# A change to a kernel

A Trainium2 kernel in raw Bass. Each change is traced through the code before it is run; then its result is given, and at the end why.

## The inputs

From the reference program:

~~~python
kernel_name = 'mk_dlrm_tower_d1_rec_r8_f4e223'
~~~

The reference program's inputs, by name, type and shape:

~~~text
r_dense_features: float32 [512, 128]
ids: int32 [512, 26]
tbl_0: float32 [1000, 128]
tbl_1: float32 [1250, 128]
tbl_2: float32 [1000, 128]
tbl_3: float32 [125000, 128]
tbl_4: float32 [1000, 128]
tbl_5: float32 [12500, 128]
tbl_6: float32 [1000, 128]
tbl_7: float32 [1000, 128]
tbl_8: float32 [1000, 128]
tbl_9: float32 [1000, 128]
tbl_10: float32 [1250, 128]
tbl_11: float32 [1000, 128]
tbl_12: float32 [1000, 128]
tbl_13: float32 [1250, 128]
tbl_14: float32 [1000, 128]
tbl_15: float32 [12500, 128]
tbl_16: float32 [12500, 128]
tbl_17: float32 [1250, 128]
tbl_18: float32 [12500, 128]
tbl_19: float32 [1000, 128]
tbl_20: float32 [1250, 128]
tbl_21: float32 [1250, 128]
tbl_22: float32 [1250, 128]
tbl_23: float32 [1250, 128]
tbl_24: float32 [1000, 128]
tbl_25: float32 [12500, 128]
W_top1: float32 [607, 512]
b_top1: float32 [512]
W_top2: float32 [512, 256]
b_top2: float32 [256]
W_top3: float32 [256, 1]
~~~

## The kernel

This version passes the check below.

~~~python
from contextlib import ExitStack
import concourse.bass as bass
from concourse import mybir
F32 = mybir.dt.float32
F32R = mybir.dt.float32r
I16 = mybir.dt.int16
I32 = mybir.dt.int32
U32 = mybir.dt.uint32
ALU = mybir.AluOpType
ACT = mybir.ActivationFunctionType
P = 128
HOT = (0, 2, 4, 6, 7, 8, 9, 11, 12, 14, 19, 24)
FULL, SHORT = 104, 13
APART = 7
def diagonal_at(row, chunk, n):
    if row < FULL:
        return APART * row + 1 + chunk
    i = row - FULL
    return (n + 1) * i + (APART, APART + SHORT * (n + 1), 2 * APART)[chunk]
def cold_fields(F):
    return [f for f in range(F) if f not in HOT]
def dlrm_tower(nc, ids, hot_ids, dense, hot_tables, tables, w1_in, w2_in, vec_in, scratch, out):
    B, F = ids.shape
    D = dense.shape[0]
    N = F + 1
    T = B // P
    COLD = cold_fields(F)
    S = len(HOT)
    C = -(-tables[HOT[0]].shape[0] // P)
    H1, H2 = w1_in.shape[2], w2_in.shape[2]
    O1, O2 = H1 // P, H2 // P
    Q = 4
    G = P // Q
    NQ = N * Q
    R = FULL + SHORT
    assert D == P and T == 4 and N == 27 and H1 == B and O2 == 2
    assert S % 2 == 0 and all(-(-tables[f].shape[0] // P) == C for f in HOT)
    SPLITS = 4
    groups = [COLD[i:i + 4] for i in range(0, len(COLD), 4)]
    NG = len(groups)
    TABLES = 5
    RINGS = 3
    GANGS = 4
    SPAN = G // GANGS
    REPACKS = 4
    PAIRS = S // 2
    WHOLE = PAIRS - 2
    MIDDLE = B // 2
    halved = [(p, h) for h in (0, 1) for p in range(WHOLE, PAIRS)]
    picks = [(2 * p + i, c, None) for p in range(WHOLE) for c in range(C) for i in (0, 1)]
    picks += [(2 * p + i, c, h) for p, h in halved for c in range(C) for i in (0, 1)]
    used_at = {u: n + 1 for n, u in enumerate(picks)}
    in_rounds = [(2 * p, None) for p in range(WHOLE)] + [(2 * p, h) for p, h in halved]
    made = [(s, c, h) for s, h in in_rounds for c in range(C - (1 if s else 2))]
    made_at = {u: n + 1 for n, u in enumerate(made)}
    by_act = [(s, c, h) for s, h in in_rounds for c in range(C - (1 if s else 2), C)]
    act_at = {u: n + 1 for n, u in enumerate(by_act)}
    kept = [(s, None) for s in range(2 * WHOLE)] + [(2 * p + i, h) for p, h in halved for i in (0, 1)]
    kept_at = {u: n + 1 for n, u in enumerate(kept)}
    BEHIND = {(1, 3): 0, (1, 7): 1, (2, 7): 2, (3, 3): 3, (3, 7): 4, (4, 3): 5, (4, 7): 6, (5, 7): 7}
    EARLY = len(BEHIND)
    assert list(BEHIND.values()) == list(range(EARLY)) and EARLY == 2 * NG and PAIRS == 6 and S % SPLITS == 0
    PARTS = [4, 4] + [2] * (S - 2)
    lows = [(s, i) for i in range(4) for s in (0, 1)]
    lows += [(2 * p + s, i) for p in range(1, PAIRS) for i in range(2) for s in (0, 1)]
    low_at = {u: n + 1 for n, u in enumerate(lows)}
    LOW_BEHIND = {0: (0, 0, 2, 2, 3, 4, 5, 5)}
    LOW_BEHIND.update({p: (0, 1, 3, 4) for p in range(1, WHOLE - 1)})
    LOW_BEHIND.update({WHOLE - 1: (0, 1, 3, 4, 5, 6), WHOLE: (1, 2), WHOLE + 1: (2, 3, 4, 5)})
    LEAD = 4
    HALVES = 2
    IN_HALVES = 4
    highs = [(s, i) for p in range(IN_HALVES // 2) for i in range(HALVES) for s in (2 * p, 2 * p + 1)]
    highs += [(s, None) for s in range(IN_HALVES, S)]
    hi_at = {u: n + 1 for n, u in enumerate(highs)}
    WARM = 12
    IDS_FIRST = (2, 4, S)
    AHEAD = 3
    with ExitStack() as ctx:
        def sb(name, shape, dt):
            return ctx.enter_context(nc.sbuf_tensor(name, shape, dt))
        def ps(name, shape, dt):
            return ctx.enter_context(nc.psum_tensor(name, shape, dt))
        def sem(name):
            return ctx.enter_context(nc.semaphore(name))
        ids_i = sb("ids_i", [P, T, F], I32)
        ids_bc = sb("ids_bc", [P, S, B], I16)
        ident = sb("ident", [P, P], F32)
        row_of = sb("row_of", [P, C], F32)
        row_of_i = sb("row_of_i", [P, C], I32)
        dense_t = sb("dense_t", [P, B], F32)
        rows = sb("rows", [P, RINGS, len(COLD), D], F32)
        table = sb("table", [P, TABLES, C, D], F32)
        table_hi = sb("table_hi", [P, SPLITS, C, D], F32R)
        table_lo = sb("table_lo", [P, SPLITS, C, D], F32R)
        one_hot = sb("one_hot", [P, C, 2, B], F32R)
        vecs_t = sb("vecs_t", [P, T, G, N, Q], F32)
        gram_s = sb("gram_s", [P, 2, N, G], F32)
        pairs = sb("pairs", [R, 2, Q, 3 * G], F32)
        w1 = sb("w1", [P, 5, H1], F32)
        w2 = sb("w2", [P, O1, H2], F32)
        vec = sb("vec", [P, O1 + 2 * O2], F32)
        h1 = sb("h1", [P, 2, O1, P], F32)
        square = h1[:].rearrange("p t o b -> p t (o b)")
        h2 = sb("h2", [P, 2, O2, P], F32)
        y = sb("y", [1, P, T], F32)
        first_ids = ids_bc[0:2, 0, :]
        first_ids_f = one_hot[0:2, C - 1, 0, :]
        chosen = one_hot[0:2, C - 1, 1, 0:2 * P].rearrange("k (s p) -> k s p", s=2)
        turned = [ps(f"turned{i}", [P, 4, P], F32) for i in range(2)]
        gram = [ps(f"gram{i}", [P, 4 * P], F32) for i in range(GANGS)]
        acc = [ps(f"acc{i}", [P, B], F32) for i in range(2)]
        ids_landed = sem("ids_landed")
        hot_ids_landed = [sem(f"hot_ids_landed{i}") for i in range(len(IDS_FIRST))]
        table_landed = [sem(f"table_landed{s}") for s in range(S)]
        half_landed = [sem(f"half_landed{s}") for s in range(2)]
        dense_landed = sem("dense_landed")
        w1_landed = sem("w1_landed")
        rest_landed = sem("rest_landed")
        group_landed = [[sem(f"group_landed{t}_{j}") for j in range(NG)] for t in range(T)]
        ident_zero = sem("ident_zero")
        chosen_ready = sem("chosen_ready")
        first_ids_ready = sem("first_ids_ready")
        ids_spread = sem("ids_spread")
        ids_kept_act = sem("ids_kept_act")
        ids_kept_dve = sem("ids_kept_dve")
        ident_ready = sem("ident_ready")
        iota_ready = sem("iota_ready")
        rows_ready = sem("rows_ready")
        tried = sem("tried")
        hi_ready = sem("hi_ready")
        lo_ready = sem("lo_ready")
        hot_dve = sem("hot_dve")
        hot_square = sem("hot_square")
        hot_act = sem("hot_act")
        hot_used = sem("hot_used")
        hot_kept = sem("hot_kept")
        dense_kept = sem("dense_kept")
        group_turned = sem("group_turned")
        group_kept_act = sem("group_kept_act")
        group_kept_dve = sem("group_kept_dve")
        gram_ready = sem("gram_ready")
        moved_act = sem("moved_act")
        moved_dve = sem("moved_dve")
        written = [sem(f"written{t}") for t in range(T)]
        repacked = [sem(f"repacked{t}") for t in range(T)]
        w1_ready = sem("w1_ready")
        acc_ready = sem("acc_ready")
        acc_kept = sem("acc_kept")
        out_written = sem("out_written")
        def one(t):
            return [("one", t, o) for o in range(O1)]
        def rest(t):
            return [("two", t, 0), ("two", t, 1), ("three", t, 0)]
        work = []
        for k in range(0, 2 * GANGS, 2):
            work += [("pick", k // GANGS, 2 * (k % GANGS) + n) for n in range(4)]
            work += [("gram", k // GANGS, k % GANGS), ("gram", k // GANGS, k % GANGS + 1)]
        work += [("turn", 2, 0), ("turn", 2, 1), ("one", 0, 0), ("turn", 2, 2), ("one", 0, 1), ("turn", 2, 3), ("one", 0, 2)]
        work += [("gram", 2, 0), ("one", 0, 3), ("gram", 2, 1), ("two", 0, 0), ("gram", 2, 2), ("two", 0, 1), ("gram", 2, 3)]
        work += [("turn", 3, 0), ("three", 0, 0)] + one(1)
        work += [("turn", 3, 1), ("two", 1, 0), ("turn", 3, 2), ("two", 1, 1), ("turn", 3, 3), ("three", 1, 0)]
        work += [("gram", 3, 0), ("gram", 3, 1), ("one", 2, 0), ("gram", 3, 2), ("gram", 3, 3)] + one(2)[1:]
        work += [("dense", T - 1, o) for o in range(O1)] + rest(2)[:2] + one(3)[:1] + rest(2)[2:] + one(3)[1:] + rest(3)
        layers = [u for u in work if u[0] in ("one", "two", "three")]
        acc_number = {u: n for n, u in enumerate(layers)}
        in_turn = [u for u in layers if u[:2] != ("one", T - 1)]
        follows = {u: in_turn[n - 2] for n, u in enumerate(in_turn) if n >= 2}
        def layer_bank(kind, t, o):
            if (kind, t) == ("one", T - 1):
                return turned[o][:].rearrange("d k b -> d (k b)")[:, 0:P] if o < 2 else gram[o - 2][:, 0:P]
            return acc[in_turn.index((kind, t, o)) % 2][:, 0:P]
        def hot_bank(s, h):
            bank = turned[s % 2][:].rearrange("d k b -> d (k b)") if s // 2 % 2 == 0 else acc[s % 2][:]
            return bank if h is None else bank[:, 0:MIDDLE]
        def hot_columns(s, h):
            return slice(0, B) if h is None else slice(MIDDLE * (s // 2 % 2), MIDDLE * (s // 2 % 2) + MIDDLE)
        def hot_samples(h):
            return slice(0, B) if h is None else slice(MIDDLE * h, MIDDLE * (h + 1))
        def two_of_hots(s, c, h):
            return one_hot[:, c, :, hot_columns(s, h)]
        def one_of_hots(s, c, h):
            return one_hot[:, c, s % 2, hot_columns(s, h)]
        def place_before(s, h):
            if h is None:
                return (s - 2, None)
            return (s - 2 if s // 2 == WHOLE else s - 4, None) if h == 0 else (s, 0)
        def slots(t, first, count):
            return vecs_t[:, t, :, first:first + count, :].rearrange("d g n s -> d n g s")
        def group_bank(t, j):
            n = group_number(t, j)
            return gram[n % 4][:].rearrange("p (k b) -> p k b", k=4) if n < EARLY else turned[n % 2][:]
        def group_number(t, j):
            return NG * t + j
        def gram_bank(g):
            return gram[g % GANGS][:, 0:SPAN * N].rearrange("p (i m) -> p m i", m=N)
        def gram_place(g):
            t, k = divmod(g, GANGS)
            return gram_s[:, t % 2, :, SPAN * k:SPAN * k + SPAN]
        def load_hot_ids(queue, i):
            a, b = (0, *IDS_FIRST)[i:i + 2]
            src = hot_ids[a:b, :].rearrange("(o s) b -> o s b", o=1).to_broadcast([P, b - a, B])
            queue.dma_start(ids_bc[:, a:b, :], src).then_inc(hot_ids_landed[i], 16)
        def write(queue, t, samples):
            queue.wait_ge(moved_act, GANGS // 2 * (t + 1))
            queue.wait_ge(moved_dve, GANGS // 2 * (t + 1))
            for s in samples:
                queue.dma_start(scratch[t, s], gram_s[G * s:G * s + G, t % 2, :, :].rearrange("p m g -> p (m g)")
                                ).then_inc(written[t], 16)
        def every(t, apart, first, count, units):
            flat = scratch[t].rearrange("s n x -> s (n x)")[:, first * G:(first + apart * count) * G]
            return flat.rearrange("s (n x) -> n s x", n=count)[:, :, 0:units * G]
        def repack(queue, t, parts):
            queue.wait_ge(written[t], 16 * Q)
            if t >= 2:
                queue.wait_ge(acc_ready, acc_number["one", t - 2, O1 - 1] + 1)
            for part in parts:
                if part == 0:
                    to = pairs[0:FULL, t % 2, :, :]
                    src = every(t, APART, 1, FULL, 3)
                else:
                    c = part - 1
                    to = pairs[FULL:R, t % 2, :, c * G:c * G + G]
                    src = every(t, N + 1, diagonal_at(FULL, c, N), SHORT, 1)
                queue.dma_start(to, src).then_inc(repacked[t], 16)
        block = ctx.enter_context(nc.Block())
        @block.sync
        def _(sp):
            def load_table(s):
                if s >= TABLES:
                    sp.wait_ge(lo_ready, low_at[s - TABLES, PARTS[s - TABLES] - 1])
                sp.dma_start(table[:, s % TABLES, :, :],
                             hot_tables[:, s * C:(s + 1) * C, :]).then_inc(table_landed[s], 16)
            half = C // HALVES
            for s in (0, 1):
                sp.dma_start(table[:, s, 0:half, :], hot_tables[:, s * C:s * C + half, :]).then_inc(half_landed[s], 16)
            for s in (0, 1):
                sp.dma_start(table[:, s, half:C, :], hot_tables[:, s * C + half:s * C + C, :]).then_inc(table_landed[s], 16)
            for s in range(2, S):
                if s >= AHEAD:
                    sp.wait_ge(table_landed[s - AHEAD], 16)
                load_table(s)
                if s == 2:
                    load_hot_ids(sp, 1)
                if s == 3:
                    load_hot_ids(sp, 2)
                if s == 5:
                    sp.dma_start(dense_t[:], dense).then_inc(dense_landed, 16)
            sp.dma_start(w1[:], w1_in).then_inc(w1_landed, 16)
            sp.dma_start(w2[:], w2_in).then_inc(rest_landed, 16)
            sp.dma_start(vec[:], vec_in).then_inc(rest_landed, 16)
            for t in range(T):
                write(sp, t, (0, 1))
                repack(sp, t, (0, 1) if t == T - 1 else range(REPACKS))
            sp.wait_ge(acc_kept, len(layers))
            sp.dma_start(out.rearrange("(a b) o -> a (b o)", a=1),
                         y[:].rearrange("a p t -> a (p t)")).then_inc(out_written, 16)
            sp.wait_ge(out_written, 16)
        @block.gpsimd
        def _(pool):
            pool.memset(ident[:], 0.0).then_inc(ident_zero, 1)
            pool.iota(row_of_i[:], pattern=[[1, C]], base=0, channel_multiplier=C).then_inc(iota_ready, 1)
            pool.wait_ge(ident_zero, 1)
            pool.affine_select(out=ident[:], in_=ident[:], compare_op=ALU.not_equal, fill=1.0, base=0,
                               pattern=[[-1, P]], channel_multiplier=1).then_inc(ident_ready, 1)
            pool.wait_ge(ids_landed, 16)
            for t in range(T):
                for j, group in enumerate(groups):
                    if t >= RINGS:
                        pool.wait_ge(group_turned, group_number(t - RINGS, j) + 1)
                    for f in group:
                        pool.indirect_dma_start(
                            rows[:, t % RINGS, COLD.index(f), :], None, tables[f],
                            bass.IndirectOffsetOnAxis(ap=ids_i[:, t, f:f + 1].bitcast(U32), axis=0),
                        ).then_inc(group_landed[t][j], 16)
        @block.vector
        def _(dve):
            dve.wait_ge(iota_ready, 1)
            nc.vector.tensor_copy(row_of[:], row_of_i[:]).then_inc(rows_ready, 1)
            dve.wait_ge(rows_ready, 1)
            dve.wait_ge(ident_ready, 1)
            nc.vector.tensor_copy(chosen, ident[0:2, 0:2].rearrange("k (s o) -> k s o", o=1).to_broadcast([2, 2, P])
                                  ).then_inc(chosen_ready, 1)
            dve.wait_ge(hot_ids_landed[0], 16)
            nc.vector.tensor_copy(first_ids_f, first_ids).then_inc(first_ids_ready, 1)
            dve.wait_ge(ids_spread, 2)
            nc.vector.tensor_copy(ids_bc[:, 1, :], acc[1][:]).then_inc(ids_kept_dve, 1)
            def ids_there(s):
                if s == 0:
                    dve.wait_ge(ids_kept_act, 1)
                    dve.wait_ge(ids_kept_dve, 1)
                if s in IDS_FIRST:
                    dve.wait_ge(hot_ids_landed[(0, *IDS_FIRST).index(s)], 16)
            def one_hots_made(p, c, h):
                if p:
                    s, was = place_before(2 * p, h)
                    dve.wait_ge(hot_used, used_at[s + 1, c, was])
                nc.vector.tensor_scalar(two_of_hots(2 * p, c, h), ids_bc[:, 2 * p:2 * p + 2, hot_samples(h)], row_of[:, c:c + 1],
                                        None, ALU.is_equal).then_inc(hot_dve, 1)
            def low_part(s, i):
                if s < IN_HALVES:
                    dve.wait_ge(hi_ready, hi_at[s, i * HALVES // PARTS[s]])
                elif i == 0:
                    dve.wait_ge(hi_ready, hi_at[s, None])
                    if s >= SPLITS:
                        dve.wait_ge(hot_used, used_at[s - SPLITS, C - 1, None])
                cs = slice(i * C // PARTS[s], (i + 1) * C // PARTS[s])
                nc.vector.tensor_tensor(table_lo[:, s % SPLITS, cs, :], table[:, s % TABLES, cs, :],
                                        table_hi[:, s % SPLITS, cs, :], ALU.subtract).then_inc(lo_ready, 1)
            ahead = iter(lows)
            for p, h in [(p, None) for p in range(WHOLE)] + [(p, 0) for p in range(WHOLE, PAIRS)]:
                ids_there(2 * p)
                for c in range(C - 1):
                    if (2 * p, c, h) in made_at:
                        one_hots_made(p, c, h)
                    for _ in range(LOW_BEHIND[p].count(c)):
                        low_part(*next(ahead))
            def step_made(n):
                p, c = WHOLE + n // C, n % C
                if p < PAIRS and c < C - 1:
                    if n >= LEAD:
                        dve.wait_ge(hot_used, used_at[2 * (WHOLE + (n - LEAD) // C) + 1, (n - LEAD) % C, 1])
                    one_hots_made(p, c, 1)
            for n in range(LEAD):
                step_made(n)
            dve.wait_ge(w1_landed, 16)
            nc.vector.tensor_tensor(w1[:, 0, :], w1[:, 0, :], w1[:, 1, :], ALU.add).then_inc(w1_ready, 1)
            def layer_kept(kind, t, o):
                n = acc_number[kind, t, o]
                dve.wait_ge(acc_ready, n + 1)
                if n == 0:
                    dve.wait_ge(rest_landed, 32)
                if kind == "three":
                    last = nc.vector.tensor_copy(y[0:1, :, t].rearrange("a (g s) -> a s g", s=4),
                                                 layer_bank(kind, t, o)[0:1, :].rearrange("a (s g) -> a s g", s=4))
                else:
                    to, bias = (h1, o) if kind == "one" else (h2, O1 + o)
                    last = nc.vector.tensor_scalar(to[:, t % 2, o, :], layer_bank(kind, t, o), vec[:, bias:bias + 1], 0.0,
                                                   ALU.add, ALU.max)
                last.then_inc(acc_kept, 1)
            def group_kept(t, j):
                dve.wait_ge(group_turned, group_number(t, j) + 1)
                nc.vector.tensor_copy(slots(t, 1 + S + 4 * j, len(groups[j])),
                                      group_bank(t, j)[:, 0:len(groups[j]), :].rearrange("d n (g s) -> d n g s", s=Q)).then_inc(group_kept_dve, 1)
            def pairs_moved(t, k):
                g = GANGS * t + k
                dve.wait_ge(gram_ready, g + 1)
                if k == 1 and t >= 2:
                    dve.wait_ge(written[t - 2], 16 * Q)
                nc.vector.tensor_copy(gram_place(g), gram_bank(g)).then_inc(moved_dve, 1)
            for kind, t, i in work:
                if kind == "pick":
                    step_made(C * t + i + LEAD)
                elif kind == "turn":
                    group_kept(t, i)
                elif kind == "gram":
                    if i % 2:
                        pairs_moved(t, i)
                elif kind in ("one", "two", "three"):
                    layer_kept(kind, t, i)
        @block.scalar
        def _(act):
            act.dma_start(first_ids, hot_ids[0:2, :]).then_inc(hot_ids_landed[0], 16)
            act.dma_start(ids_i[:], ids.rearrange("(p t) f -> p t f", t=T)).then_inc(ids_landed, 16)
            act.wait_ge(ident_ready, 1)
            nc.scalar.activation(square[:, 0, 0:1], ident[:, 0:1], ACT.Square).then_inc(tried, 1)
            act.wait_ge(tried, 1)
            act.wait_ge(ids_spread, 1)
            nc.scalar.activation(ids_bc[:, 0, :], acc[0][:], ACT.Copy).then_inc(ids_kept_act, 1)
            def squared(s, h=None, c=C - 1):
                n = act_at[s, c, h]
                if n == 1:
                    act.wait_ge(rows_ready, 1)
                if n == 1:
                    act.wait_ge(ids_kept_act, 1)
                    act.wait_ge(ids_kept_dve, 1)
                if not h and s in IDS_FIRST:
                    act.wait_ge(hot_ids_landed[(0, *IDS_FIRST).index(s)], 16)
                if n > 1:
                    act.wait_ge(hot_act, n - 1)
                nc.scalar.activation(square[:, :, hot_columns(s, h)], ids_bc[:, s:s + 2, hot_samples(h)],
                                     ACT.Square, scale=-1.0, bias=row_of[:, c:c + 1]).then_inc(hot_square, 1)
            def hot_last(s, h=None, c=C - 1):
                act.wait_ge(hot_square, act_at[s, c, h])
                if s:
                    then, was = place_before(s, h)
                    act.wait_ge(hot_used, used_at[then + 1, c, was])
                nc.scalar.activation(two_of_hots(s, c, h), square[:, :, hot_columns(s, h)], ACT.Relu,
                                     scale=-1.0, bias=1.0).then_inc(hot_act, 1)
            def keep_hot(s, h=None):
                act.wait_ge(hot_used, used_at[s, C - 1, h])
                tiles = slice(0, T) if h is None else slice(T // 2 * h, T // 2 * (h + 1))
                nc.scalar.activation(vecs_t[:, tiles, :, 1 + s, :].rearrange("d t g s -> d (t g) s"),
                                     hot_bank(s, h).rearrange("d (x s) -> d x s", s=Q), ACT.Copy).then_inc(hot_kept, 1)
            def groups_kept(p):
                for at in BEHIND:
                    if at[0] == p:
                        group_kept(*divmod(BEHIND[at], NG))
            def group_kept(t, j):
                act.wait_ge(group_turned, group_number(t, j) + 1)
                nc.scalar.activation(slots(t, 1 + S + 4 * j, len(groups[j])),
                                     group_bank(t, j)[:, 0:len(groups[j]), :].rearrange("d n (g s) -> d n g s", s=Q), ACT.Copy).then_inc(group_kept_act, 1)
            def high_part(s):
                act.wait_ge(table_landed[s], 16)
                if s >= SPLITS:
                    act.wait_ge(hot_used, used_at[s - SPLITS, C - 1, None])
                nc.scalar.activation(table_hi[:, s % SPLITS, :, :], table[:, s % TABLES, :, :],
                                     ACT.Copy).then_inc(hi_ready, 1)
            half = C // HALVES
            for s in (0, 1):
                act.wait_ge(half_landed[s], 16)
                nc.scalar.activation(table_hi[:, s, 0:half, :], table[:, s, 0:half, :], ACT.Copy).then_inc(hi_ready, 1)
            for s in (0, 1):
                act.wait_ge(table_landed[s], 16)
                nc.scalar.activation(table_hi[:, s, half:C, :], table[:, s, half:C, :], ACT.Copy).then_inc(hi_ready, 1)
            squared(0, c=C - 2)
            hot_last(0, c=C - 2)
            squared(0)
            hot_last(0)
            for i in range(HALVES):
                for s in (2, 3):
                    act.wait_ge(table_landed[s], 16)
                    nc.scalar.activation(table_hi[:, s, i * half:(i + 1) * half, :], table[:, s, i * half:(i + 1) * half, :],
                                         ACT.Copy).then_inc(hi_ready, 1)
            squared(2)
            keep_hot(0)
            keep_hot(1)
            for p in range(1, WHOLE):
                high_part(2 * p + 2)
                if p > 1:
                    high_part(2 * p + 3)
                hot_last(2 * p)
                if p > 1:
                    keep_hot(2 * p - 2)
                    keep_hot(2 * p - 1)
                if p == 1:
                    high_part(5)
                    act.wait_ge(dense_landed, 16)
                    for t in range(T):
                        last = nc.scalar.activation(vecs_t[:, t, :, 0, :],
                                                    dense_t[:, t * P:t * P + P].rearrange("d (s g) -> d g s", s=Q), ACT.Copy)
                    last.then_inc(dense_kept, 1)
                squared(2 * p + 2, None if p + 1 < WHOLE else 0)
                groups_kept(p)
            hot_last(S - 4, 0)
            high_part(S - 2)
            high_part(S - 1)
            keep_hot(S - 6)
            keep_hot(S - 5)
            squared(S - 2, 0)
            groups_kept(PAIRS - 2)
            hot_last(S - 2, 0)
            keep_hot(S - 4, 0)
            keep_hot(S - 3, 0)
            squared(S - 4, 1)
            hot_last(S - 4, 1)
            squared(S - 2, 1)
            groups_kept(PAIRS - 1)
            keep_hot(S - 2, 0)
            keep_hot(S - 1, 0)
            hot_last(S - 2, 1)
            def pairs_moved(t, k):
                g = GANGS * t + k
                act.wait_ge(gram_ready, g + 1)
                if k == 0 and t >= 2:
                    act.wait_ge(written[t - 2], 16 * Q)
                nc.scalar.activation(gram_place(g), gram_bank(g), ACT.Copy).then_inc(moved_act, 1)
            for kind, t, i in work:
                if kind == "pick" and i == C - 1:
                    keep_hot(2 * (WHOLE + t), 1)
                    keep_hot(2 * (WHOLE + t) + 1, 1)
                if kind == "gram":
                    if i % 2 == 0:
                        pairs_moved(t, i)
                    if i == GANGS - 1:
                        write(act, t, (2, 3))
                        if t == T - 1:
                            repack(act, t, (2, 3))
        @block.tensor
        def _(pe):
            def turn(t, j):
                n = group_number(t, j)
                if 4 <= n < EARLY:
                    pe.wait_ge(group_kept_act, n - 3)
                if n >= EARLY:
                    if n < EARLY + 2:
                        pe.wait_ge(hot_kept, kept_at[S - 1, 1])
                    else:
                        pe.wait_ge(group_kept_dve, n - EARLY - 1)
                pe.wait_ge(group_landed[t][j], 16 * len(groups[j]))
                for i, f in enumerate(groups[j]):
                    last = nc.tensor.transpose(group_bank(t, j)[:, i, :], rows[:, t % RINGS, COLD.index(f), :], ident[:])
                last.then_inc(group_turned, 1)
            def hot(s, c, h):
                if c == 0 and s >= 4:
                    pe.wait_ge(hot_kept, kept_at[(s, 0) if h else (s - 4, None)])
                if s < IN_HALVES and c % (C // HALVES) == 0:
                    pe.wait_ge(hi_ready, hi_at[s, c * HALVES // C])
                elif c == 0 and not h and s >= IN_HALVES:
                    pe.wait_ge(hi_ready, hi_at[s, None])
                first = s // 2 * 2
                if (first, c, h) in act_at:
                    pe.wait_ge(hot_act, act_at[first, c, h])
                else:
                    pe.wait_ge(hot_dve, made_at[first, c, h])
                picked = one_of_hots(s, c, h)
                nc.tensor.matmul(hot_bank(s, h), table_hi[:, s % SPLITS, c, :], picked, start=(c == 0), stop=False)
                pe.wait_ge(lo_ready, low_at[s, c * PARTS[s] // C])
                nc.tensor.matmul(hot_bank(s, h), table_lo[:, s % SPLITS, c, :], picked,
                                 start=False, stop=(c == C - 1)).then_inc(hot_used, 1)
            def gram_products(t, k):
                g = GANGS * t + k
                if k == 0:
                    if t == 0:
                        pe.wait_ge(hot_kept, kept_at[S - 1, 0])
                        pe.wait_ge(dense_kept, 1)
                        pe.wait_ge(group_kept_act, EARLY)
                    if t >= 1:
                        pe.wait_ge(group_kept_dve, NG * (t + 1) - EARLY)
                if t:
                    pe.wait_ge(moved_dve if k % 2 else moved_act, GANGS // 2 * (t - 1) + k // 2 + 1)
                for i in range(SPAN):
                    for s in range(Q):
                        one = vecs_t[:, t, SPAN * k + i, :, s]
                        last = nc.tensor.matmul(gram[k][G * s:G * s + N, i * N:i * N + N], one, one,
                                                start=True, stop=True)
                last.then_inc(gram_ready, 1)
            def dense_part(t, o):
                if (t, o) == (0, 0):
                    pe.wait_ge(w1_ready, 1)
                if t == T - 1 and o >= 2:
                    pe.wait_ge(moved_dve if o % 2 else moved_act, GANGS // 2 * t + 1)
                nc.tensor.matmul(layer_bank("one", t, o), w1[:, 0, o * P:o * P + P], dense_t[:, t * P:t * P + P],
                                 start=True, stop=False)
            def layer(kind, t, o):
                oc = slice(o * P, o * P + P)
                bank = layer_bank(kind, t, o)
                if (kind, t, o) in in_turn[:2]:
                    pe.wait_ge(hot_kept, kept_at[S - 1, 1])
                if (kind, t, o) in follows:
                    pe.wait_ge(acc_kept, acc_number[follows[kind, t, o]] + 1)
                if kind == "one":
                    if t < T - 1:
                        dense_part(t, o)
                    if o == 0:
                        pe.wait_ge(repacked[t], 16 * REPACKS)
                    for c in range(3):
                        last = nc.tensor.matmul(bank, w1[0:R, 2 + c, oc],
                                                pairs[:, t % 2, :, c * G:c * G + G],
                                                start=False, stop=(c == 2))
                elif kind == "two":
                    if (t, o) == (0, 0):
                        pe.wait_ge(rest_landed, 32)
                    for c in range(O1):
                        if o == 0:
                            pe.wait_ge(acc_kept, acc_number["one", t, c] + 1)
                        last = nc.tensor.matmul(bank, w2[:, c, oc], h1[:, t % 2, c, :],
                                                start=(c == 0), stop=(c == O1 - 1))
                else:
                    for c in range(O2):
                        pe.wait_ge(acc_kept, acc_number["two", t, c] + 1)
                        last = nc.tensor.matmul(bank[0:1, :], vec[:, O1 + O2 + c:O1 + O2 + c + 1],
                                                h2[:, t % 2, c, :], start=(c == 0), stop=(c == O2 - 1))
                last.then_inc(acc_ready, 1)
            pe.wait_ge(ident_ready, 1)
            for _ in range(WARM // 3):
                nc.tensor.matmul(gram[0][:, 0:P], ident[:], ident[:], start=True, stop=True)
            pe.wait_ge(chosen_ready, 1)
            pe.wait_ge(first_ids_ready, 1)
            for s in (0, 1):
                nc.tensor.matmul(acc[s][:], chosen[:, s, :], first_ids_f, start=True, stop=True).then_inc(ids_spread, 1)
            for _ in range(WARM // 3):
                nc.tensor.matmul(gram[0][:, 0:P], ident[:], ident[:], start=True, stop=True)
            for s, c, h in picks:
                if h == 1:
                    break
                hot(s, c, h)
                if s % 2 and (s // 2, c) in BEHIND:
                    turn(*divmod(BEHIND[s // 2, c], NG))
            for kind, t, i in work:
                if kind == "pick":
                    hot(2 * (WHOLE + t), i, 1)
                    hot(2 * (WHOLE + t) + 1, i, 1)
                elif kind == "turn":
                    turn(t, i)
                elif kind == "gram":
                    gram_products(t, i)
                elif kind == "dense":
                    dense_part(t, i)
                elif kind in ("one", "two", "three"):
                    layer(kind, t, i)
def kernel(**inputs):
    import numpy as _np
    import concourse.bacc as _bacc
    from concourse import mybir as _mybir
    from concourse.bass_utils import run_bass_kernel_spmd as _run
    given = {name: _np.ascontiguousarray(value) for name, value in inputs.items()}
    ids = given["ids"]
    batch, fields = ids.shape
    n, tiles = fields + 1, batch // P
    dense = given["r_dense_features"]
    width = dense.shape[1]
    cold = cold_fields(fields)
    tables = [given[f"tbl_{f}"] for f in range(fields)]
    hot_ids = ids[:, list(HOT)].reshape(P, tiles, len(HOT)).transpose(2, 1, 0).reshape(len(HOT), batch)
    dense_t = dense.reshape(P // 4, 4, tiles, width).transpose(3, 2, 1, 0).reshape(width, batch)
    hot = []
    for f in HOT:
        rows, wide = tables[f].shape
        chunks = -(-rows // P)
        padded = _np.zeros((P * chunks, wide), tables[f].dtype)
        padded[:rows] = tables[f]
        hot.append(padded.reshape(P, chunks, wide))
    w_top1 = given["W_top1"]
    hidden = w_top1.shape[1]
    field_of = [0] + [f + 1 for f in HOT] + [f + 1 for f in cold]
    pair_at = {pair: i for i, pair in enumerate((i, j) for i in range(n) for j in range(i + 1, n))}
    w1 = _np.zeros((P, 5, hidden), w_top1.dtype)
    w1[:, 0] = w_top1[:width]
    w1[:, 1] = w_top1[-width:]
    for row in range(FULL + SHORT):
        for c in range(3):
            pair = tuple(sorted(field_of[i] for i in divmod(diagonal_at(row, c, n), n)))
            w1[row, 2 + c] = w_top1[width + pair_at[pair]]
    w2 = given["W_top2"].reshape(hidden // P, P, -1).transpose(1, 0, 2)
    vec = _np.concatenate([given[name].reshape(-1, P).T for name in ("b_top1", "b_top2", "W_top3")], axis=1)
    nc = _bacc.Bacc("TRN2", target_bir_lowering=False, num_devices=1)
    arrays, aps = {}, {}
    sent = {"ids": ids, "hot_ids": hot_ids.astype(_np.int16), "dense": dense_t, "hot": _np.concatenate(hot, axis=1),
            "W_top1": w1, "W_top2": w2, "vec": vec}
    sent.update({f"tbl_{f}": tables[f] for f in cold})
    for name, value in sent.items():
        a = _np.ascontiguousarray(value)
        arrays[f"in_{name}"] = a
        aps[name] = nc.dram_tensor(f"in_{name}", a.shape, _mybir.dt.from_np(a.dtype), kind="ExternalInput").ap()
    scratch = nc.dram_tensor("scratch", (tiles, 4, P // 4, n * P // 4), _mybir.dt.float32, kind="Internal").ap()
    out = nc.dram_tensor("out_y", (batch, 1), _mybir.dt.float32, kind="ExternalOutput").ap()
    dlrm_tower(nc, aps["ids"], aps["hot_ids"], aps["dense"], aps["hot"],
               [aps[f"tbl_{f}"] if f in cold else tables[f] for f in range(fields)],
               aps["W_top1"], aps["W_top2"], aps["vec"], scratch, out)
    r = _run(nc, [arrays], core_ids=[0])
    return r.results[0]["out_y"]
~~~

## The check

Each version is built for the chip and then run in the instruction-level simulator with its race detector on. The run must end, and the outputs must be finite and agree with the reference within bounds. A version can fail by a data race, a semaphore race, a deadlock, NaN or inf, wrong values, a read of memory that it has not written, or a refusal by the build. The simulator fills memory that was never written with NaN and refuses most reads of bytes that still belong to an earlier tile.

## Change 1, to the kernel above

~~~diff
--- before.py
+++ after.py
@@ -73,7 +73,7 @@
     highs = [(s, i) for p in range(IN_HALVES // 2) for i in range(HALVES) for s in (2 * p, 2 * p + 1)]
     highs += [(s, None) for s in range(IN_HALVES, S)]
     hi_at = {u: n + 1 for n, u in enumerate(highs)}
-    WARM = 12
+    WARM = (3, 4)
     IDS_FIRST = (2, 4, S)
     AHEAD = 3
     with ExitStack() as ctx:
@@ -103,10 +103,10 @@
         h1 = sb("h1", [P, 2, O1, P], F32)
         square = h1[:].rearrange("p t o b -> p t (o b)")
         h2 = sb("h2", [P, 2, O2, P], F32)
-        y = sb("y", [1, P, T], F32)
+        y = sb("y", [P, T], F32)
         first_ids = ids_bc[0:2, 0, :]
-        first_ids_f = one_hot[0:2, C - 1, 0, :]
-        chosen = one_hot[0:2, C - 1, 1, 0:2 * P].rearrange("k (s p) -> k s p", s=2)
+        first_ids_f = one_hot[:, C - 1, 0, :]
+        chosen = one_hot[:, C - 1, 1, 0:2 * P].rearrange("k (s p) -> k s p", s=2)
         turned = [ps(f"turned{i}", [P, 4, P], F32) for i in range(2)]
         gram = [ps(f"gram{i}", [P, 4 * P], F32) for i in range(GANGS)]
         acc = [ps(f"acc{i}", [P, B], F32) for i in range(2)]
@@ -120,10 +120,10 @@
         group_landed = [[sem(f"group_landed{t}_{j}") for j in range(NG)] for t in range(T)]
         ident_zero = sem("ident_zero")
         chosen_ready = sem("chosen_ready")
+        zeros_ready = sem("zeros_ready")
         first_ids_ready = sem("first_ids_ready")
         ids_spread = sem("ids_spread")
         ids_kept_act = sem("ids_kept_act")
-        ids_kept_dve = sem("ids_kept_dve")
         ident_ready = sem("ident_ready")
         iota_ready = sem("iota_ready")
         rows_ready = sem("rows_ready")
@@ -159,8 +159,8 @@
         work += [("turn", 2, 0), ("turn", 2, 1), ("one", 0, 0), ("turn", 2, 2), ("one", 0, 1), ("turn", 2, 3), ("one", 0, 2)]
         work += [("gram", 2, 0), ("one", 0, 3), ("gram", 2, 1), ("two", 0, 0), ("gram", 2, 2), ("two", 0, 1), ("gram", 2, 3)]
         work += [("turn", 3, 0), ("three", 0, 0)] + one(1)
-        work += [("turn", 3, 1), ("two", 1, 0), ("turn", 3, 2), ("two", 1, 1), ("turn", 3, 3), ("three", 1, 0)]
-        work += [("gram", 3, 0), ("gram", 3, 1), ("one", 2, 0), ("gram", 3, 2), ("gram", 3, 3)] + one(2)[1:]
+        work += [("turn", 3, 1), ("two", 1, 0), ("turn", 3, 2), ("turn", 3, 3), ("two", 1, 1)]
+        work += [("gram", 3, 0), ("gram", 3, 1), ("three", 1, 0), ("gram", 3, 2), ("gram", 3, 3)] + one(2)
         work += [("dense", T - 1, o) for o in range(O1)] + rest(2)[:2] + one(3)[:1] + rest(2)[2:] + one(3)[1:] + rest(3)
         layers = [u for u in work if u[0] in ("one", "two", "three")]
         acc_number = {u: n for n, u in enumerate(layers)}
@@ -253,8 +253,7 @@
                 write(sp, t, (0, 1))
                 repack(sp, t, (0, 1) if t == T - 1 else range(REPACKS))
             sp.wait_ge(acc_kept, len(layers))
-            sp.dma_start(out.rearrange("(a b) o -> a (b o)", a=1),
-                         y[:].rearrange("a p t -> a (p t)")).then_inc(out_written, 16)
+            sp.dma_start(out, y[:]).then_inc(out_written, 16)
             sp.wait_ge(out_written, 16)
         @block.gpsimd
         def _(pool):
@@ -279,16 +278,19 @@
             nc.vector.tensor_copy(row_of[:], row_of_i[:]).then_inc(rows_ready, 1)
             dve.wait_ge(rows_ready, 1)
             dve.wait_ge(ident_ready, 1)
-            nc.vector.tensor_copy(chosen, ident[0:2, 0:2].rearrange("k (s o) -> k s o", o=1).to_broadcast([2, 2, P])
+            nc.vector.memset(first_ids_f.bitcast(F32), 0.0).then_inc(zeros_ready, 1)
+            nc.vector.tensor_copy(chosen, ident[:, 0:2].rearrange("k (s o) -> k s o", o=1).to_broadcast([P, 2, P])
                                   ).then_inc(chosen_ready, 1)
+            dve.wait_ge(zeros_ready, 1)
             dve.wait_ge(hot_ids_landed[0], 16)
-            nc.vector.tensor_copy(first_ids_f, first_ids).then_inc(first_ids_ready, 1)
-            dve.wait_ge(ids_spread, 2)
-            nc.vector.tensor_copy(ids_bc[:, 1, :], acc[1][:]).then_inc(ids_kept_dve, 1)
+            nc.vector.tensor_copy(first_ids_f[0:2, :], first_ids).then_inc(first_ids_ready, 1)
+            for s in (0, 1):
+                dve.wait_ge(ids_spread, s + 1)
+                last = nc.vector.tensor_scalar(one_hot[:, 0, s, :], acc[s][:], row_of[:, 0:1], None, ALU.is_equal)
+            last.then_inc(hot_dve, 1)
             def ids_there(s):
                 if s == 0:
-                    dve.wait_ge(ids_kept_act, 1)
-                    dve.wait_ge(ids_kept_dve, 1)
+                    dve.wait_ge(ids_kept_act, 2)
                 if s in IDS_FIRST:
                     dve.wait_ge(hot_ids_landed[(0, *IDS_FIRST).index(s)], 16)
             def one_hots_made(p, c, h):
@@ -311,7 +313,7 @@
             for p, h in [(p, None) for p in range(WHOLE)] + [(p, 0) for p in range(WHOLE, PAIRS)]:
                 ids_there(2 * p)
                 for c in range(C - 1):
-                    if (2 * p, c, h) in made_at:
+                    if (2 * p, c, h) in made_at and (p or c):
                         one_hots_made(p, c, h)
                     for _ in range(LOW_BEHIND[p].count(c)):
                         low_part(*next(ahead))
@@ -331,8 +333,7 @@
                 if n == 0:
                     dve.wait_ge(rest_landed, 32)
                 if kind == "three":
-                    last = nc.vector.tensor_copy(y[0:1, :, t].rearrange("a (g s) -> a s g", s=4),
-                                                 layer_bank(kind, t, o)[0:1, :].rearrange("a (s g) -> a s g", s=4))
+                    last = nc.vector.tensor_copy(y[:, t:t + 1], layer_bank(kind, t, o)[:, 0:1])
                 else:
                     to, bias = (h1, o) if kind == "one" else (h2, O1 + o)
                     last = nc.vector.tensor_scalar(to[:, t % 2, o, :], layer_bank(kind, t, o), vec[:, bias:bias + 1], 0.0,
@@ -365,15 +366,15 @@
             act.wait_ge(ident_ready, 1)
             nc.scalar.activation(square[:, 0, 0:1], ident[:, 0:1], ACT.Square).then_inc(tried, 1)
             act.wait_ge(tried, 1)
-            act.wait_ge(ids_spread, 1)
-            nc.scalar.activation(ids_bc[:, 0, :], acc[0][:], ACT.Copy).then_inc(ids_kept_act, 1)
+            for s in (0, 1):
+                act.wait_ge(ids_spread, s + 1)
+                nc.scalar.activation(ids_bc[:, s, :], acc[s][:], ACT.Copy).then_inc(ids_kept_act, 1)
             def squared(s, h=None, c=C - 1):
                 n = act_at[s, c, h]
                 if n == 1:
                     act.wait_ge(rows_ready, 1)
                 if n == 1:
-                    act.wait_ge(ids_kept_act, 1)
-                    act.wait_ge(ids_kept_dve, 1)
+                    act.wait_ge(ids_kept_act, 2)
                 if not h and s in IDS_FIRST:
                     act.wait_ge(hot_ids_landed[(0, *IDS_FIRST).index(s)], 16)
                 if n > 1:
@@ -559,17 +560,17 @@
                 else:
                     for c in range(O2):
                         pe.wait_ge(acc_kept, acc_number["two", t, c] + 1)
-                        last = nc.tensor.matmul(bank[0:1, :], vec[:, O1 + O2 + c:O1 + O2 + c + 1],
-                                                h2[:, t % 2, c, :], start=(c == 0), stop=(c == O2 - 1))
+                        last = nc.tensor.matmul(bank[:, 0:1], h2[:, t % 2, c, :], vec[:, O1 + O2 + c:O1 + O2 + c + 1],
+                                                start=(c == 0), stop=(c == O2 - 1))
                 last.then_inc(acc_ready, 1)
             pe.wait_ge(ident_ready, 1)
-            for _ in range(WARM // 3):
+            for _ in range(WARM[0]):
                 nc.tensor.matmul(gram[0][:, 0:P], ident[:], ident[:], start=True, stop=True)
             pe.wait_ge(chosen_ready, 1)
             pe.wait_ge(first_ids_ready, 1)
             for s in (0, 1):
                 nc.tensor.matmul(acc[s][:], chosen[:, s, :], first_ids_f, start=True, stop=True).then_inc(ids_spread, 1)
-            for _ in range(WARM // 3):
+            for _ in range(WARM[1]):
                 nc.tensor.matmul(gram[0][:, 0:P], ident[:], ident[:], start=True, stop=True)
             for s, c, h in picks:
                 if h == 1:
@@ -634,9 +635,9 @@
         arrays[f"in_{name}"] = a
         aps[name] = nc.dram_tensor(f"in_{name}", a.shape, _mybir.dt.from_np(a.dtype), kind="ExternalInput").ap()
     scratch = nc.dram_tensor("scratch", (tiles, 4, P // 4, n * P // 4), _mybir.dt.float32, kind="Internal").ap()
-    out = nc.dram_tensor("out_y", (batch, 1), _mybir.dt.float32, kind="ExternalOutput").ap()
+    out = nc.dram_tensor("out_y", (P, tiles), _mybir.dt.float32, kind="ExternalOutput").ap()
     dlrm_tower(nc, aps["ids"], aps["hot_ids"], aps["dense"], aps["hot"],
                [aps[f"tbl_{f}"] if f in cold else tables[f] for f in range(fields)],
                aps["W_top1"], aps["W_top2"], aps["vec"], scratch, out)
     r = _run(nc, [arrays], core_ids=[0])
-    return r.results[0]["out_y"]
+    return _np.ascontiguousarray(r.results[0]["out_y"].reshape(4, P // 4, tiles).transpose(1, 0, 2)).reshape(batch, 1)
~~~

### Trace

1. The hunks in order.
 - `WARM` becomes `(3, 4)`, the counts of warm matmuls into `gram[0]`.
 - `y` becomes `[P, T]`. `first_ids_f` and `chosen` cover 128 partitions of `one_hot[:, C-1]`.
 - `zeros_ready` is added and `ids_kept_dve` removed.
 - `work` is reordered around `turn(3, 3)`, `two(1, 1)`, `three(1, 0)` and `one(2, 0)`.
 - The output DMA is a plain `out, y[:]`.
 - DVE gains a memset and a wider `chosen`. It makes `one_hot[:, 0, s, :]` straight from `acc[s]`, and the loop skips (p, c) = (0, 0).
 - ACT copies both `acc` banks to `ids_bc`, and the waits become `ids_kept_act, 2`.
 - Layer three swaps its operands and writes `bank[:, 0:1]`.
 - `out_y` is `(P, tiles)` and is permuted on the host.

2. Is the spread matmul's K=128 operand fully written? `nc.vector.memset(first_ids_f.bitcast(F32), 0.0)` fills 128 partitions x 512 columns. `first_ids_f[0:2, :]` is rewritten only after `dve.wait_ge(zeros_ready, 1)` and the ids DMA. `chosen[k, s, p] = ident[k, s]`, so partitions 2 to 127 are 0. PE waits for `chosen_ready` and `first_ids_ready`, and the latter follows the memset. The sum is `ids[s, b]` plus zeros. The memset is 4-byte through the F32 view, and zero has the same bits in either form. The other producers of these bytes write F32R as before. The printed lines show no rule against the view.

3. Does ACT overwrite `first_ids` (`ids_bc[0:2, 0, :]`) while DVE still reads it? ACT needs `ids_spread` 1. That increment comes from a matmul behind `first_ids_ready`, which is the completion of the DVE read. Closed.

4. Semaphore values. `ids_spread` goes 0, 1, 2 from two PE matmuls in order, and both readers wait `s + 1`. `ids_kept_act` reaches 2, both times from ACT. The DVE wait in `ids_there(0)` and the ACT wait in `squared` with n == 1 both ask for 2. The removed `ids_kept_dve` had its waits in those two places, and both are replaced.

5. `hot_dve`: the first entry of `made` is (0, 0, None), value 1. The new `last.then_inc(hot_dve, 1)` gives that 1 after the s = 1 instruction. The s = 0 instruction sits ahead of it on DVE, a strict FIFO. The loop skips only p = 0, c = 0 through `and (p or c)`, so c = 1 still gives 2. The `low_part` calls at c = 0 still run. Counts agree.

6. Contents of the direct one-hots: `acc[s]` holds ids as fp32, compared with `row_of[:, 0:1]`, which is ready by `rows_ready`. Small integers times 1.0 are the same values that the I16 copy held. PSUM input with an SBUF pointer scalar is legal on DVE, and there is only one PSUM tensor input. `one_hot[:, 0]` has no earlier user. `first_ids_f` and `chosen` lie in chunk C-1; BEHIND and its `(p, 7)` entries point to C = 8, so chunk 0 is apart. Closed.

7. When are the bytes in chunk C-1 overwritten? `hot_last(0)` writes them on ACT after `squared`, which waited for two `ids_kept_act`. Each of those follows its spread matmul, so PE has finished reading.

8. Is `acc` reused too soon? `hot(2, 0, None)` starts in `acc[0]`. It waits for `hi_ready` of s = 2, which ACT makes after both id copies, and for `hot_dve` `made_at[2, 0]`, which DVE makes after both direct reads. The same holds for `acc[1]`. No write meets an open read.

9. Do ACT and DVE read one bank at once? ACT: `act.wait_ge(ids_spread, s + 1)` then reads `acc[s][:]`. DVE: `dve.wait_ge(ids_spread, s + 1)` then reads `acc[s][:]`. Before, ACT took bank `acc[0]` and DVE `acc[1]`. Now both may read `acc[0]` after value 1, on all four quadrants, and nothing orders them. The Trainium skill's PSUM page says that two engines on one bank and quadrant collide, reads against reads included. This is a real hardware hazard. As a memory race it is two reads of unchanging bytes, with no write among them, so a detector of conflicting accesses has nothing to order. Whether the check also models read-read bank collision is not shown. It stays the open risk.

10. Work order. The layer sequence is still `one(1)`, two(1,0), two(1,1), three(1,0), one(2,0) onward, so `acc_number`, `follows` and the banks are unchanged. `turn(3, 3)` has n = 15 and waits `group_kept_dve` 6, which is group (3, 1). DVE keeps that before `two(1, 0)`, so it is reachable. `turn(3, 2)` waits 5. `gram(3, 0)` waits 8, which group (3, 3) gives; DVE reaches it before `two(1, 1)`.

11. `three(1, 0)` waits for `acc_kept` of `two(1, 1)`. DVE keeps that before `pairs_moved(3, 1)` and keeps three after it. PE has issued `gram(3, 1)` before three, so both engines agree on the order. `gram(3, 1)` on DVE needs `written[1]` at 64; those writes rest on the gram(1) moves, long done. `one(2, 0)` needs `repacked[2]` at 64, whose `repack` needs `written[2]` and `one(0, 3)`, both earlier. `repack` 3 waits for `one(1, 3)`, also earlier. No cycle.

12. Reuse by the last tile: dense (3, 0) and (3, 1) use `turned`, whose groups were kept at value 8 before `gram(3, 0)`. Dense (3, 2) and (3, 3) wait for `moved` 7, which is `gram(3, 0)` on ACT and `gram(3, 1)` on DVE. `h1[:, 0]` is rewritten after `one(2, o)` on PE, behind `two(0, *)`. `h2[:, 1]` is rewritten by `two(3)`, behind `three(1, 0)`. Closed.

13. Layer three: stationary `h2[:, t%2, c, :]` is [128, 128], moving `vec` is [128, 1], output `[128, 1]`; out = h2ᵀ·w, fp32 throughout. `start` clears that bank's bits, and no other group is open in that `acc` bank because `follows` waits for its keeper. DVE copies `bank[:, 0:1]` to `y[:, t:t+1]`, all 128 partitions written for t = 0 to 3. The final wait on `acc_kept, len(layers)` covers all four.

14. Sample order: partition of `y` is s·32 + g. Old code placed it at p = 4g + s, then at p·T + t. The host's `reshape(4, 32, 4).transpose(1, 0, 2)` gives [g, s, t], flattening to (4g + s)·4 + t. For s = 1, g = 0, t = 2 both give 6. The DMA's two sides are both [128, 4].

15. Warm matmuls, 3 and 4 of them, use `ident` after `ident_ready` and write `gram[0]`. `turn(0, 0)` later overwrites it on the same queue.

16. Weighing: values, counts and orders close. The riskiest access is the shared read of `acc[s]` by ACT and DVE. Against later writers it is closed by `hi_ready` and `hot_dve` before `hot(2, 0)`; between the two readers nothing closes it but the absence of a write. The forecast is a pass, with a bank conflict as the first alternative.

Verdict before the run: it passes the check (chance of passing: 66 in 100).

### Result

The version failed with a data race.

~~~text
PsumBankConflict: PSUM bank conflict (core 0): Activation READ(acc0) and the earlier DVE READ(acc0) both use PSUM bank 6, partitions 0-31, and nothing orders them: the earlier instruction is DVE instruction #5 and engine Activation is only synchronized with DVE instructions through #4.
Prior Instruction I-320 : DVE TensorScalarPtr wait:S[ids_spread]>=1 out=[dt.float32r@one_hot_set:[[8192, 128], [1, 512]]] in=[dt.float32@acc0_set:[[512, 128], [1, 512]], dt.float32@row_of_set:[[8, 128], [1, 1]]] op0=AluOpType.is_equal reverse0=False op1=AluOpType.bypass reverse1=False apply_transpose=False is_tensor_scalar_addr=False is_scalar_tensor_tensor=False is_tensor_tensor_scan=False negate_second_output=False 
Current Instruction I-596 : ACT Activation wait:S[ids_spread]>=1 out=[dt.int16@ids_bc_set:[[6144, 128], [1, 512]]] in=[dt.float32@acc0_set:[[512, 128], [1, 512]], 0, 1, 0] func=ActivationFunctionType.Copy  update:S[ids_kept_act]++1
~~~

## Trying a fix

Step 9 named it: I-596, the ACT copy of `acc[0]`, and I-320, DVE instruction #5, share PSUM bank 6, with ACT synchronized only through #4. The `acc[1]` pair has the same slip. ACT must wait for `hot_dve` 1, which follows both DVE reads.

~~~diff
--- before.py
+++ after.py
@@ -367,4 +367,5 @@
             nc.scalar.activation(square[:, 0, 0:1], ident[:, 0:1], ACT.Square).then_inc(tried, 1)
             act.wait_ge(tried, 1)
+            act.wait_ge(hot_dve, 1)
             for s in (0, 1):
                 act.wait_ge(ids_spread, s + 1)
~~~

The first `hot_dve` increment sits on the DVE read of `acc[1]`, behind that of `acc[0]`, so one wait separates both pairs. Neither DVE read needs ACT's copies, so no cycle forms. The second increment follows `ids_kept_act` 2, hence the new wait, so the count is safe. Later `acc` writers already wait for both readers. What remains is a fault that this early stop hid, perhaps in the reordered tail or in layer three. Chance of passing: 87 in 100.

The patched version passed the check.

The pass confirms that ordering ACT behind DVE removes the conflict and that no other fault shows in this check; the patched version was not run on a chip. The patch cures both pairs but adds order: ACT's copy of `acc[0]` now also waits for DVE's read of `acc[1]`, an overlap given up. So "must wait for `hot_dve` 1" is too strong: for `acc[0]`, a count on the first DVE read would do.

## Why change 1 failed

The deciding rule is the one in the Trainium skill's PSUM page that step 9 cites: any two engines on one bank and quadrant have to be kept apart, even when both only read. Before the change each bank of spread ids had one reader, ACT on `acc[0]` and DVE on `acc[1]`. A chip can be harmed too, where the two reads overlap in time: that page measures error 1004 and mostly wrong data in colliding reads.

The trace in hindsight. Step 9 found the exact pair and cited the page that forbids it. It then discounted the pair for the check with "As a memory race it is two reads of unchanging bytes", and kept it only as an open risk. The result reports it as a data race, so bank use had to be judged by bank and quadrant, as the cited page does, not by changed bytes.

Step 16 carried this on by treating the absence of a write as if it closed the step, and ranked a pass first. Step 8 showed only that later writers wait for both readers, which says nothing about the readers between themselves. The patched version supplies that missing order with a wait of one reader on the other. The counts in steps 4, 5 and 10 agree with the code.

To carry over. When a change brings a second engine, reader or writer, to a PSUM bank and quadrant, look for an order between the two engines' accesses themselves, by one semaphore or through a chain of them. A shared wait on the producer does not order them, and having no write does not excuse them.
